# A change to a kernel

A Trainium2 kernel in raw Bass. Each change is traced through the code before it is run; then its result is given, and at the end why.

## The inputs

From the reference program:

~~~python
kernel_name = 'mk_perceiver_d4_seqx_r4_8d9d63'
~~~

The reference program's inputs, by name, type and shape:

~~~text
x: float32 [16, 64, 256]
ctx_1024: float32 [16, 1601, 256]
mask_Bx1x1xS2_fk0: float32 [16, 1, 1, 1601]
mask_BxS2_ik0: int32 [16, 1601]
L0_xattn_Wq: float32 [256, 256]
L0_xattn_bq: float32 [256]
L0_xattn_Wk: float32 [256, 256]
L0_xattn_bk: float32 [256]
L0_xattn_Wv: float32 [256, 256]
L0_xattn_bv: float32 [256]
L0_xattn_Wo: float32 [256, 256]
L0_xattn_bo: float32 [256]
L0_attn_qkv_w: float32 [768, 256]
L0_attn_proj_w: float32 [256, 256]
L0_attn_proj_b: float32 [256]
L0_attn_slopes: float32 [16]
L0_ffn_gate_w: float32 [64, 256]
L0_ffn_gate_bias: float32 [64]
L0_ffn_Wg: float32 [64, 176, 256]
L0_ffn_Wu: float32 [64, 176, 256]
L0_ffn_Wd: float32 [64, 256, 176]
L0_ffn_Sg: float32 [352, 256]
L0_ffn_Su: float32 [352, 256]
L0_ffn_Sd: float32 [256, 352]
L1_xattn_Wq: float32 [256, 256]
L1_xattn_bq: float32 [256]
L1_xattn_Wk: float32 [256, 256]
L1_xattn_bk: float32 [256]
L1_xattn_Wv: float32 [256, 256]
L1_xattn_bv: float32 [256]
L1_xattn_Wo: float32 [256, 256]
L1_xattn_bo: float32 [256]
L1_attn_Wq: float32 [256, 1024]
L1_attn_Wk: float32 [256, 1024]
L1_attn_Wv: float32 [256, 1024]
L1_attn_Wo: float32 [1024, 256]
L1_ffn_fast_b: float32 [16, 16]
L1_ffn_w_fc: float32 [1024, 256]
L1_ffn_w_proj: float32 [256, 1024]
L1_ffn_u: float32 [1024, 16]
L1_ffn_v: float32 [16, 256]
L1_ffn_gate: float32 []
L2_xattn_Wq: float32 [256, 256]
L2_xattn_bq: float32 [256]
L2_xattn_Wk: float32 [256, 256]
L2_xattn_bk: float32 [256]
L2_xattn_Wv: float32 [256, 256]
L2_xattn_bv: float32 [256]
L2_xattn_Wh: float32 [256, 256]
L2_xattn_bh: float32 [256]
L2_attn_lower_bound: float32 [256]
L2_attn_W_in: float32 [256, 768]
L2_attn_b_in: float32 [768]
L2_attn_W_out: float32 [256, 256]
L2_attn_b_out: float32 [256]
L2_attn_gamma: float32 [256]
L2_attn_beta: float32 [256]
L2_ffn_router_w: float32 [256, 14]
L2_ffn_w1: float32 [14, 256, 512]
L2_ffn_b1: float32 [14, 512]
L2_ffn_w2: float32 [14, 512, 256]
L2_ffn_b2: float32 [14, 256]
L3_xattn_Wq: float32 [256, 256]
L3_xattn_bq: float32 [256]
L3_xattn_Wk: float32 [256, 256]
L3_xattn_bk: float32 [256]
L3_xattn_Wv: float32 [256, 256]
L3_xattn_bv: float32 [256]
L3_xattn_Wo: float32 [256, 256]
L3_xattn_bo: float32 [256]
L3_attn_Wq: float32 [256, 256]
L3_attn_bq: float32 [256]
L3_attn_Wk: float32 [256, 256]
L3_attn_bk: float32 [256]
L3_attn_Wv: float32 [256, 256]
L3_attn_bv: float32 [256]
L3_ffn_W1: float32 [1024, 256]
L3_ffn_b1: float32 [1024]
L3_ffn_W2: float32 [256, 1024]
L3_ffn_b2: float32 [256]
L3_ffn_scale: float32 []
~~~

## The kernel

This version passes the check below. Parts that the changes do not touch are left out, as marked.

~~~python
from collections import namedtuple
from contextlib import ExitStack, contextmanager
import numpy as np
import concourse.bass as bass
from concourse import mybir
F32 = mybir.dt.float32
I32 = mybir.dt.int32
F32R = mybir.dt.float32r
ALU = mybir.AluOpType
ACT = mybir.ActivationFunctionType
AX = mybir.AxisListType
P = 128
B, S, D = 16, 64, 256
TOK = B * S
# ... lines 15 to 17 left out
CTX = 1601
HEADS = 16
PAIRS = HEADS // 2
KEY_TILES = -(-CTX // P)
# ... lines 22 to 25 left out
def stage(nc, names):
    sems = [nc.alloc_semaphore(f"{n}_{nc.next_id()}") for n in names.split()]
# ... lines 28 to 32 left out
def spread(ap, shape):
    return ap.to_broadcast(list(shape))
class Net:
    def __init__(self, nc, dram, ctx):
        self.nc, self.dram = nc, dram
        self.ctx = ctx
# ... lines 39 to 41 left out
        self.narrow = self.actT
        self.ident = self.sb("ident", [P, P])
        self.stack2 = self.sb("stack2", [P, S])
# ... lines 45 to 51 stand in the diff
        self.next_in = nc.alloc_semaphore("next_in")
        self.next_count = 0
        self.cleared = nc.alloc_semaphore("cleared")
        whole = [ctx.enter_context(nc.psum_tensor(f"banks{i}", [P, 2048], F32)) for i in range(2)]
        self.quads = [q[:].rearrange("p (j n) -> p j n", j=4) for q in whole]
# ... lines 57 to 63 left out
    def sb(self, name, shape, dt=F32, ctx=None):
        return (ctx or self.ctx).enter_context(self.nc.sbuf_tensor(name, shape, dt))
    def load_next(self, sp, w, bias, into=None):
        sp.dma_start((into or self.next_w)[:], self.dram[w].rearrange("(c p) n -> p c n", p=P)).then_inc(self.next_in, 16)
        self.next_count += 16
        if bias:
            sp.dma_start(self.next_b[:], spread(self.dram[bias], (P, D))).then_inc(self.next_in, 16)
            self.next_count += 16
    def load_keys(self, sp, wk):
        sp.dma_start(self.next_w[:], self.dram[wk].rearrange("(c p) n -> p c n", p=P)).then_inc(self.next_in, 16)
        first = self.narrow[:].rearrange("p c n -> p (c n)")[:, 0:CTX]
        sp.dma_start(first, self.dram["ctxT"][0, 1]).then_inc(self.next_in, 16)
# ... lines 76 to 78 left out
def load_all(net):
    nc, d = net.nc, net.dram
    with stage(nc, "loaded eps_set") as (block, loaded, eps_set):
        @block.sync
        def _(sp):
            sp.dma_start(net.x[:], d["x"].rearrange("(t p) n -> p t n", p=P)).then_inc(loaded, 16)
# ... lines 85 to 92 stand in the diff
            nc.vector.memset(net.ones[:], 1.0).then_inc(eps_set, 1)
            dve.wait_ge(eps_set, 2)
def norm(net, tag, src, gamma, beta, ahead):
    nc, d = net.nc, net.dram
    with ExitStack() as mem, stage(nc, "chain stats_ready std_ready xn_ready turned taken cols") as (
# ... lines 98 to 123 left out
        def _(act):
            act.wait_ge(stats_ready, TILES)
            nc.scalar.activation(std[:], mv[:, :, 1], ACT.Sqrt, bias=net.eps[:, 0:1]).then_inc(std_ready, 1)
            act.wait_ge(cols, 32)
            for t in range(TILES):
                act.wait_ge(turned, t + 1)
                for c in range(KC):
                    last = nc.scalar.activation(net.xnT[:, c, t * P:(t + 1) * P], net.bank(t % 8)[:, c * P:(c + 1) * P],
                                                ACT.Identity, scale=gb[:, c:c + 1], bias=gb[:, KC + c:KC + c + 1])
# ... lines 133 to 140 left out
                last.then_inc(turned, 1)
Add = namedtuple("Add", "w bias chunks src w_sb ahead", defaults=(KC, None, None, True))
Query = namedtuple("Query", "w bias wk mask m_rows")
# ... lines 144 to 153 stand in the diff
        stats = net.sb(tag + "_stats", [P, TILES, 6], ctx=mem)
        mv = net.sb(tag + "_mv", [P, TILES, 2], ctx=mem)
        std = net.sb(tag + "_std", [P, TILES], ctx=mem)
        rstd = net.sb(tag + "_rstd", [P, TILES], ctx=mem)
        if xn is None:
            xn = net.sb(tag + "_xn", [P, TILES, D], ctx=mem)
        warm = net.sb(tag + "_warm", [P, 1], ctx=mem)
        mask = query.mask if query else None
        if query:
            wq = net.sb(tag + "_wq", [P, KC, D], ctx=mem)
# ... lines 164 to 170 stand in the diff
        MASK_AT = 1
        if query:
            @block.sync
            def _(sp):
                sp.dma_start(wq[:], d[query.w].rearrange("(c p) n -> p c n", p=P)).then_inc(wq_in, 16)
                sp.dma_start(col[:], d[query.bias]).then_inc(wq_in, 16)
                if mask:
# ... lines 178 to 186 stand in the diff
            def _(pool):
                pool.wait_ge(net.next_in, net.next_count)
                for t in range(TILES):
                    nc.gpsimd.tensor_tensor(net.x[:, t, :], net.x[:, t, :], net.next_b[:], ALU.add).then_inc(biased, 1)
        @block.tensor
        def _(pe):
# ... lines 193 to 201 left out
            for t in range(TILES + LEAD):
                if add and t < TILES:
                    if t >= 4:
                        pe.wait_ge(added, t - 3)
# ... lines 206 to 223 left out
        def _(dve):
            for t in range(TILES + 1):
# ... lines 226 to 233 left out
                if t < TILES:
                    if add:
                        dve.wait_ge(added, t + 1)
                    nc.vector.bn_stats(stats[:, t, :], net.x[:, t, :]).then_inc(stats_ready, 1)
                if t:
                    dve.wait_ge(rstd_ready, t)
                    nc.vector.tensor_scalar(xn[:, t - 1, :], net.x[:, t - 1, :], mv[:, t - 1, 0:1], rstd[:, t - 1:t],
                                            ALU.subtract, ALU.mult).then_inc(xn_ready, 1)
# ... lines 242 to 244 left out
                if mask and t == MASK_AT:
                    dve.wait_ge(mask_in, 16)
                    if mask == "mask_f32":
                        nc.vector.tensor_scalar(m[:], m[:], -1e9, None, ALU.mult).then_inc(m_full, 1)
                    else:
                        nc.vector.tensor_scalar(m[:], m[:].bitcast(I32), 0.0, -3e38, ALU.is_equal, ALU.mult).then_inc(m_full, 1)
# ... lines 251 to 259 stand in the diff
                                            ALU.add, ALU.mult).then_inc(q_ready, 1)
                dve.wait_ge(q_ready, 4)
        @block.scalar
        def _(act):
            def deviation(t):
                act.wait_ge(var_ready, t + 1)
                nc.scalar.activation(std[:, t:t + 1], mv[:, t, 1:2], ACT.Sqrt, bias=net.eps[:, 0:1]).then_inc(std_ready, 1)
            def take(t):
                act.wait_ge(turned, t + 1)
                nc.scalar.activation(net.xnT[:, :, t * P:(t + 1) * P], turns[t].rearrange("p (c n) -> p c n", c=KC),
                                     ACT.Copy).then_inc(taken, 1)
            nc.scalar.activation(warm[:], net.eps[:, 0:1], ACT.Sqrt)
            for t in range(TILES + LEAD):
                if t >= LEAD:
# ... lines 274 to 294 stand in the diff
    EVEN = CTX + CTX % 2
# ... lines 296 to 307 stand in the diff
        wl = net.sb(tag + "_wl", [P, 2, KC, D], F32R, ctx=mem)
        col = net.sb(tag + "_bk", [P, KC], ctx=mem)
        bvb = net.sb(tag + "_bv", [P, D], ctx=mem)
        raw = net.sb(tag + "_raw", [P, CTX], ctx=mem)
        ch = net.sb(tag + "_ch", [P, 2, KC, EVEN], F32R, ctx=mem)
        cl = net.sb(tag + "_cl", [P, 2, KC, EVEN], F32R, ctx=mem)
        kT = net.sb(tag + "_kT", [P, KC, CTX], ctx=mem)
        v = net.sb(tag + "_v", [P, 2, KEY_TILES, PAIRS * WINDOW], ctx=mem)
# ... lines 316 to 322 stand in the diff
        z = net.sb(tag + "_z", [P, 4, 32], F32R, ctx=mem)
        nm = net.sb(tag + "_nmT", [P, 2, P], F32R, ctx=mem)
# ... lines 325 to 328 left out
        sets = [[net.bank(4 * n + j) for j in range(4)] for n in range(2)]
        zero = net.sb(tag + "_zero", [P, CLEAR_TILES * D], ctx=mem) if clear is not None else None
        raw_v = first_p[:].rearrange("p j t q -> p (j t q)")[:, 0:KC * D].rearrange("p (c f) -> p c f", c=KC)
        even_raw, first_raw = (buf[:].rearrange("p c n -> p (c n)")[:, 0:CTX] for buf in (net.xnT, net.actT))
# ... lines 333 to 351 left out
        def shifted(k):
            return k % 4 == 3 and 0 <= k // 4 + 1 < B * KC
        def weighed(k):
            return k % 2 == 0 and 0 <= k // 2 - 1 < 2 * B * KC
# ... lines 356 to 359 left out
        @block.sync
        def _(sp):
# ... lines 362 to 376 stand in the diff
            sp.wait_ge(low_done, 2)
            load_context(1, 0)
            sp.wait_ge(wk_low, 1)
            net.load_next(sp, *ahead)
            if clear is not None:
                sp.wait_ge(zero_set, 1)
            for b in range(B - 2):
                for k in range(KC):
# ... lines 385 to 391 stand in the diff
                        rows = clear[n * CLEAR_TILES * P:(n + 1) * CLEAR_TILES * P, :].rearrange("(p j) n -> p (j n)", p=P)
# ... lines 393 to 400 stand in the diff
                nc.gpsimd.memset(v[:, u].rearrange("p t (h w) -> p (t h) w", w=WINDOW)[:, :, 16:32], 1.0).then_inc(sums_set, 1)
            pool.wait_ge(low_done, 2)
            for b in range(1, B):
                for k in range(KC):
                    pool.wait_ge(high_done, 2 * b + k + 1)
                    nc.gpsimd.tensor_tensor(cl[:, b % 2, k, 0:CTX], staged(b, k), ch[:, b % 2, k, 0:CTX],
                                            ALU.subtract).then_inc(low_done, 1)
        @block.tensor
        def _(pe):
            def wait_copied(k):
                if keyed(k):
                    pe.wait_ge(k_taken, k + CYCLES + 1)
                else:
                    if scored(k):
                        pe.wait_ge(exp_done, 4 * k + 4)
                    if shifted(k):
                        pe.wait_ge(nm_ready, k // 4 + 2)
# ... lines 418 to 421 left out
            def wait_exp(k, banks):
                if scored(k):
                    pe.wait_ge(exp_done, 4 * k + banks)
            def scores(k):
                b, c, g = place(k)
                u, mine = b % 2, sets[k % 2]
                if g == 0:
# ... lines 429 to 445 stand in the diff
                        r = slice(32 * j, 32 * j + 32)
                        last = nc.tensor.matmul(mine[j][0:n, (t - lo) * P:(t - lo + 1) * P], kT[r, c, t * P:t * P + n],
                                                qb[r, u, c], start=False, stop=True, skip_group_check=True)
                last.then_inc(s_full, 1)
            def maxima(k):
                b, c, g = place(k + 5)
# ... lines 452 to 470 stand in the diff
                u, c, bank = half // KC % 2, half % KC, sets[k % 2][0]
                lo, hi = PARTS[part]
                for e in range(2):
                    for t in range(lo, hi):
                        w = P if t < KEY_TILES - 1 else LAST_KEYS
                        for j in range(4):
                            at = (4 * c + j) * WINDOW + 16 * e
                            last = nc.tensor.matmul(bank[32 * j:32 * j + 32, e * S:(e + 1) * S], v[0:w, u, t, at:at + 32],
                                                    probabilities(j, t, t + 1)[0:w, 0, e * S:(e + 1) * S],
                                                    start=(t == lo), stop=(t == hi - 1))
                last.then_inc(pv_full, 1)
            def project_v(k):
                n = k + 4
                u, bank = n // CYCLES % 2, sets[k % 2][value_bank(k)]
                if n == 0:
                    pe.wait_ge(wv_low, 1)
                lo, hi = VALUE_TILES[n % CYCLES]
# ... lines 488 to 494 left out
            def project_k(k):
# ... lines 496 to 499 left out
                lo, hi = KEYS[g]
# ... lines 501 to 506 left out
            def cycle(k):
# ... lines 508 to 516 left out
                if weighed(k):
                    wait_exp(k, 1)
                    if not scored(k):
                        pe.wait_ge(exp_done, 4 * TOTAL)
# ... lines 521 to 526 left out
                if shifted(k):
                    wait_exp(k, 4)
                    pe.wait_ge(z_ready, k // 4 + 2)
                    nc.tensor.transpose(sets[k % 2][3][:, 0:P], z[:].rearrange("p j r -> p (j r)").bitcast(F32),
                                        net.ident[:]).then_inc(z_turned, 1)
                if keyed(k):
                    wait_exp(k, 1 + key_bank(k))
# ... lines 534 to 540 stand in the diff
        @block.vector
        def _(dve):
            def take_max(k):
# ... lines 544 to 551 stand in the diff
                dve.wait_ge(max_done, unit + 1)
                nc.vector.tensor_reduce(negmax[:], pm[:, c], AX.X, ALU.max, negate=True).then_inc(z_step, 1)
                dve.wait_ge(z_step, 2 * half + 1)
                nc.vector.tensor_copy(z[:, :, 2], negmax[:]).then_inc(z_step, 1)
                dve.wait_ge(z_step, 2 * half + 2)
                nc.vector.tensor_tensor(z[:, :, 3], negmax[:], z[:, :, 2], ALU.subtract).then_inc(z_ready, 1)
            def take_weighed(k):
                n = k // 2 - 1
                half, part = n // 2, n % 2
                c, bank = half % KC, sets[k % 2][0]
                mine = acc[:, c].rearrange("p e s -> p (e s)")
                dve.wait_ge(pv_full, n + 1)
                if part == 0:
                    if half >= KC:
                        dve.wait_ge(o_step, 6 * (half // KC))
                    nc.vector.tensor_copy(mine, bank[:, 0:2 * S]).then_inc(o_taken, 1)
# ... lines 568 to 570 left out
            def take_v(k):
                n = k + 4
                u, bank = n // CYCLES % 2, sets[k % 2][value_bank(k)]
                lo, hi = VALUE_TILES[n % CYCLES]
                dve.wait_ge(v_full, n + 1)
                for t in range(lo, hi):
                    w = P if t < KEY_TILES - 1 else LAST_KEYS
                    heads = v[0:w, u, t].rearrange("p (h x f) -> p h x f", x=3, f=16)[:, :, 0:3:2]
                    ins = nc.vector.tensor_tensor(
# ... lines 580 to 602 left out
            def take_q(b):
                for e in range(2):
                    nc.vector.tensor_scalar(qb[:, b % 2, :, e * S:(e + 1) * S], qT[:, :, b * S:(b + 1) * S],
                                            net.parity[:, 12 + e:13 + e], None, ALU.mult).then_inc(q_staged, 1)
            def cycle(k):
# ... lines 608 to 616 left out
                if b >= 1 and c == 0 and g == 1:
                    divide(b - 1)
                if 1 <= b < B - 1 and c == 0 and g == 2:
# ... lines 620 to 628 stand in the diff
            take_q(1)
            dve.wait_ge(wk_high, 1)
            nc.vector.tensor_tensor(wl[:, 0], net.next_w[:], wh[:, 0], ALU.subtract).then_inc(wk_low, 1)
            for n, k in enumerate((1, 0)):
                dve.wait_ge(high_done, n + 1)
# ... lines 634 to 639 stand in the diff
            dve.wait_ge(out_ready, B)
        @block.scalar
        def _(act):
# ... lines 643 to 648 stand in the diff
            def split_high(b, k):
                act.wait_ge(raw_in[k], 16 * b + 16 * (1 - k))
                nc.scalar.activation(ch[:, b % 2, k, 0:CTX], staged(b, k), ACT.Copy).then_inc(high_done, 1)
            def take_shift(k):
                act.wait_ge(z_turned, k // 4 + 2)
                nc.scalar.activation(nm[:, (k // 4 + 1) % KC], sets[k % 2][3][:, 0:P], ACT.Copy).then_inc(nm_ready, 1)
            def take_keys(k):
                _, c, g = place(k)
                lo, hi = KEYS[g]
                act.wait_ge(k_full, k + CYCLES + 1)
                nc.scalar.activation(kT[:, c, lo:hi], sets[k % 2][key_bank(k)][:, 0:hi - lo], ACT.Identity,
                                     bias=col[:, c:c + 1]).then_inc(k_taken, 1)
            def cycle(k):
# ... lines 662 to 664 left out
                if c == 1 and g in (0, 2) and b + 2 < B:
# ... lines 666 to 670 left out
            act.wait_ge(net.next_in, first_in)
            nc.scalar.activation(wh[:, 0], net.next_w[:], ACT.Copy).then_inc(wk_high, 1)
            nc.scalar.activation(ch[:, 0, 1, 0:CTX], staged(0, 1), ACT.Copy).then_inc(high_done, 1)
# ... lines 674 to 679 stand in the diff
def self_attention(net, tag, width, chunks, wts, extra_bias, ahead):
    with ExitStack() as mem:
        F = chunks * P
        qT = net.sb(tag + "_qT", [P, chunks, TOK], ctx=mem)
        kT = net.sb(tag + "_kT", [P, chunks, TOK], ctx=mem)
        if len(wts) == 5:
            rotary_computed(net, tag, chunks, wts, (qT, kT))
        else:
            rotary_moved(net, tag, chunks, wts, (qT, kT))
        attend_pairs(net, tag, width, chunks, wts[-1], extra_bias, qT, kT, ahead)
# ... lines 690 to 731 left out
def rotary_moved(net, tag, chunks, wts, outs):
# ... lines 733 to 736 left out
    RING = 3
    names = "wq_in wk_in tab_in full raw_ready multiplied turned_done rotated " + " ".join(f"swapped{r}" for r in range(RING))
    with ExitStack() as mem, stage(nc, names) as (
# ... lines 740 to 743 left out
        swap = net.sb(tag + "_swap", [P, RING, TOK], ctx=mem)
# ... lines 745 to 804 left out
def attend_pairs(net, tag, width, chunks, wv, extra_bias, qT, kT, ahead):
# ... lines 806 to 811 left out
    with ExitStack() as mem, stage(nc, names) as (
# ... lines 813 to 825 left out
        if extra_bias == "alibi":
            slopes = net.sb(tag + "_slopes", [P, HEADS], ctx=mem)
            bias = net.sb(tag + "_bias", [P, HEADS, S], ctx=mem)
# ... lines 829 to 984 left out
def causal_attention(net, tag):
# ... lines 986 to 988 left out
    with ExitStack() as mem, stage(nc, names) as (
# ... lines 990 to 993 left out
        cols = net.sb(tag + "_cols", [P, 2, KC], ctx=mem)
        bvb = net.sb(tag + "_bv", [P, D], ctx=mem)
        mask = net.sb(tag + "_mask", [P, P], ctx=mem)
# ... lines 997 to 1112 left out
        def _(act):
            def take(h):
                for i, n in enumerate((1, 0)):
                    for c in range(KC):
                        m = 2 * i + c
                        act.wait_ge(qk_full, 4 * h + m + 1)
                        nc.scalar.activation(qk[:, n, c, h * HALF:(h + 1) * HALF], net.bank(m), ACT.Identity,
                                             bias=cols[:, n, c:c + 1]).then_inc(qk_ready, 1)
# ... lines 1121 to 1132 left out
    shape = (P, TILES * n * n)
# ... lines 1134 to 1143 left out
def route_groups(net, tag, score, left):
    nc, d = net.nc, net.dram
    E, G, K = 64, 8, 8
    with ExitStack() as mem, stage(nc, "w_in logits sig chain rw_ready") as (
# ... lines 1148 to 1177 left out
        def _(dve):
# ... lines 1179 to 1186 left out
            for t in range(TILES):
                for g in range(G):
                    ins = nc.vector.max(top[:, t, g], choice[:, t, g * 8:(g + 1) * 8])
# ... lines 1190 to 1197 left out
            for t in range(TILES):
                ins = nc.vector.max(best[:, t], choice[:, t])
            link(ins)
            for t in range(TILES):
                ins = nc.vector.match_replace(left[:, t], best[:, t], choice[:, t], -3e38)
# ... lines 1203 to 1211 left out
def routed_experts(net, tag, xn, score, mask, x_rows, y_rows):
    nc, d = net.nc, net.dram
    E, K = 64, 8
    GU, HID = 352, 88
    WIDTH = KC * GU + 2 * D
    SLOTS = 7
    LOAD, X_RING = 8, 3
    STORE, Y_RING = 4, 2
    RING = 16
    SHARED = 2 * TILES
# ... lines 1222 to 1228 left out
    with ExitStack() as mem, stage(nc, names) as (
# ... lines 1230 to 1234 left out
        stored, back = sems[:Y_RING], sems[Y_RING:]
        before = net.sb(tag + "_before", [P, P], ctx=mem)
        const = net.sb(tag + "_const", [P, 9], ctx=mem)
        pre = net.sb(tag + "_pre", [P, TILES + 1, E], ctx=mem)
# ... lines 1239 to 1263 left out
        cum, count = net.bank(0), net.bank(1)
# ... lines 1265 to 1484 left out
def top1_experts(net, tag, xn, x_rows, y_rows):
    nc, d = net.nc, net.dram
    E, FC = 14, 4
    o_2, o_b1, o_b2 = KC * FC * P, KC * FC * P + FC * D, KC * FC * P + FC * D + FC
    SLOTS = 6
    PART = 7
# ... lines 1491 to 1494 left out
    with ExitStack() as mem, stage(nc, names) as (
# ... lines 1496 to 1499 left out
        before = net.sb(tag + "_before", [P, P], ctx=mem)
# ... lines 1501 to 1505 left out
        first = net.sb(tag + "_first", [P, TILES], ctx=mem)
        mask = net.sb(tag + "_mask", [P, TILES, E], ctx=mem)
        mine = net.sb(tag + "_mine", [P, E], ctx=mem)
        pre = net.sb(tag + "_pre", [P, TILES, E], ctx=mem)
# ... lines 1510 to 1531 left out
        cum, count = net.bank(7)[:, 0:E], net.bank(7)[:, E:2 * E]
# ... lines 1533 to 1669 left out
        def _(act):
# ... lines 1671 to 1673 left out
            for n in range(TOP1_TILES // PART):
                rows = x_rows[n * PART * P:(n + 1) * PART * P, :].rearrange("(j p) n -> p j n", p=P)
                act.dma_start(xt[:, n * PART:(n + 1) * PART], rows).then_inc(x_in[n], 16)
            for j in range(TOP1_TILES):
# ... lines 1678 to 1680 left out
                for c in range(FC):
                    ins = nc.scalar.activation(h[:, j % 2, c], h_ps[j % 2][:, c * P:(c + 1) * P], ACT.Gelu,
                                               bias=w[:, j % SLOTS, o_b1 + c:o_b1 + c + 1])
# ... lines 1684 to 1689 left out
def ternary_hidden(net, tag, wprT):
    nc, d = net.nc, net.dram
    R = 16
    MAGIC = 12582912.0
# ... lines 1694 to 1696 left out
    with ExitStack() as mem, stage(nc, names) as (
# ... lines 1698 to 1716 left out
        def _(sp):
            for n, name in enumerate(("L1_ffn_w_fc", "L1_ffn_w_proj")):
                rows = d[name].rearrange("(t p) n -> p t n", p=P)
# ... lines 1720 to 1727 left out
        def _(dve):
# ... lines 1729 to 1733 left out
            def rounded(n, h):
# ... lines 1735 to 1740 left out
                for t in range(s.start, s.stop):
                    ins = nc.vector.tensor_scalar(q[n][:, t], w[n][:, t], rs[n][:, t:t + 1], MAGIC, ALU.mult, ALU.add)
# ... lines 1743 to 1828 left out
def scan_mixer(net, tag, y):
# ... lines 1830 to 1833 left out
    with ExitStack() as mem, stage(nc, names) as (
# ... lines 1835 to 1883 left out
        def _(act):
            act.wait_ge(tables_in, 32)
            for n in range(12):
                c, tok = FORGET_FIRST[n // 2], slice((n % 2) * HALF, (n % 2 + 1) * HALF)
                act.wait_ge(made, n + 1)
                nc.scalar.activation(net.actT[:, c, tok], net.bank(n % 8), ACT.Silu if c < 2 else ACT.Sigmoid,
                                     bias=bcols[:, c:c + 1]).then_inc(taken, 1)
# ... lines 1891 to 1944 left out
def lora_ffn(net, tag, out):
# ... lines 1946 to 1948 left out
    with ExitStack() as mem, stage(nc, names) as (
# ... lines 1950 to 2038 left out
        def _(pe):
            def hidden(h, g):
# ... lines 2041 to 2053 left out
                for x in range(4):
                    c = 4 * g + x
                    rows = slice(32 * x, 32 * x + 32)
                    nc.tensor.matmul(hidden_bank(h, g, x), e1[rows, h].rearrange("p i d -> p (i d)")[:, c * P:(c + 1) * P],
                                     c1[rows, h], start=False, stop=True).then_inc(made, 1)
            def gates(h):
                pe.wait_ge(taken, 8 * h + 8)
                for r in range(4):
                    for c in range(KC):
                        for q in range(4):
                            t = 4 * h + q
                            rows = slice(32 * q, 32 * q + 32)
# ... lines 2066 to 2069 left out
            def outputs(h):
# ... lines 2071 to 2073 left out
                for q in range(4):
                    t = 4 * h + q
                    rows = slice(32 * q, 32 * q + 32)
# ... lines 2077 to 2116 left out
        def _(act):
            act.wait_ge(table_in, 80)
            for h in range(2):
                for c in range(8):
                    act.wait_ge(made, 8 * h + c + 1)
                    nc.scalar.activation(net.actT[:, c, h * HALF:(h + 1) * HALF], hidden_bank(h, c // 4, c % 4), ACT.Gelu,
                                         bias=b1[:, c:c + 1]).then_inc(taken, 1)
def heads_reshaped(net, tag, scratch):
    nc, d = net.nc, net.dram
    names = "turned taken stored loaded turned_back taken_back"
    with ExitStack() as mem, stage(nc, names) as (block, turned, taken, stored, loaded, turned_back, taken_back):
# ... lines 2128 to 2153 left out
        def _(act):
            for t in range(TILES):
                act.wait_ge(turned, t + 1)
                nc.scalar.activation(a[:, t, :], net.bank(t)[:, 0:D], ACT.Copy).then_inc(taken, 1)
            for t in range(TILES):
                act.wait_ge(turned_back, t + 1)
                nc.scalar.activation(net.actT[:, 0:KC, t * P:(t + 1) * P],
                                     net.bank(t)[:, 0:D].rearrange("p (c n) -> p c n", c=KC), ACT.Copy).then_inc(taken_back, 1)
def program(nc, dram, out, only=None):
    with ExitStack() as ctx:
        net = Net(nc, dram, ctx)
        scratch = nc.dram_tensor("heads_scratch", (B, HEADS, S, 16), F32, kind="Internal").ap()
# ... lines 2166 to 2183 stand in the diff
            xn = net.sb("nf0_xn", [P, TILES, D], ctx=mem)
            refresh(net, "nf0", add=Add("L0_proj", "L0_proj_b"), xn=xn)
            score, mask = (net.sb(n, [P, TILES, 64], ctx=mem) for n in ("r0_score", "r0_mask"))
# ... lines 2187 to 2193 stand in the diff
            self_attention(net, "a1", 64, 8, ["L1_q", "L1_k", "L1_v"], "band", ("L1_attn_Wo", None, wo))
            refresh(net, "nf1", add=Add("L1_attn_Wo", None, 8, None, wo))
        with net.eight_chunks("act_f1"), ExitStack() as mem:
# ... lines 2197 to 2203 stand in the diff
            y = net.sb("mix_y", [P, TILES, D], ctx=mem)
            scan_mixer(net, "sm", y)
            norm(net, "ny2", y, "L2_attn_gamma", "L2_attn_beta", ("L2_attn_W_out", "L2_attn_b_out"))
        with ExitStack() as mem:
            xn = net.sb("nf2_xn", [P, TILES, D], ctx=mem)
# ... lines 2209 to 2215 stand in the diff
        with net.eight_chunks("act_f3"):
            lora_ffn(net, "lf", out)
# ... lines 2218 to 2220 left out
CLEAR_TILES = 8
CLEARS = -(-ROUTED_TILES // CLEAR_TILES)
TOP1_TILES = (TOK + 14 * (P - 1)) // P
def _columns(v, chunks):
    return np.ascontiguousarray(v.reshape(chunks, P).T)
# ... lines 2226 to 2232 left out
def _rotated(w, head_dim):
    shape = w.shape
    w = w.reshape(shape[0], -1, 2, head_dim // 2)
    return np.ascontiguousarray(w[:, :, ::-1, :].reshape(shape))
def arrange(a):
    f = np.float32
    o = {"x": np.ascontiguousarray(a["x"].reshape(TOK, D))}
    T = lambda m: np.ascontiguousarray(m.T)
    row = lambda v: np.ascontiguousarray(v.reshape(1, -1))
# ... lines 2242 to 2251 stand in the diff
    for l, wo, bo in ((0, "Wo", "bo"), (1, "Wo", "bo"), (2, "Wh", "bh"), (3, "Wo", "bo")):
        pre = f"L{l}_xattn_"
        for w in ("Wq", "Wk", "Wv", wo):
            o[pre + w] = np.ascontiguousarray(a[pre + w]) if l == 1 else T(a[pre + w])
        for v in ("bq", "bk"):
            o[pre + v] = _columns(a[pre + v], KC)
        o[pre + "bv"], o[pre + bo] = row(a[pre + "bv"]), row(a[pre + bo])
    qkv = T(a["L0_attn_qkv_w"])
    o["L0_q"], o["L0_k"], o["L0_v"] = (np.ascontiguousarray(qkv[:, n * D:(n + 1) * D]) for n in range(3))
# ... lines 2261 to 2285 left out
    def by_expert(gate, up, down):
# ... lines 2287 to 2289 left out
        rows = down.transpose(0, 2, 1).reshape(n, 2, 88, D).transpose(0, 2, 1, 3).reshape(n, 88, -1)
# ... lines 2291 to 2338 left out
~~~

## The check

Each version is built for the chip and then run in the instruction-level simulator with its race detector on. The run must end, and the outputs must be finite and agree with the reference within bounds. A version can fail by a data race, a semaphore race, a deadlock, NaN or inf, wrong values, a read of memory that it has not written, or a refusal by the build. The simulator fills memory that was never written with NaN and refuses most reads of bytes that still belong to an earlier tile.

## Change 1, to the kernel above

~~~diff
--- before.py
+++ after.py
@@ -45,7 +45,6 @@
         self.ones = self.sb("ones", [P, P])
         self.parity = self.sb("parity", [P, 14])
         self.eps = self.sb("eps", [P, 1])
-        self.swap = self.sb("swap", [P, P])
         self.qT = self.sb("qT", [P, KC, TOK])
         self.next_w = self.sb("next_w", [P, KC, D])
         self.next_b = self.sb("next_b", [P, D])
@@ -85,8 +84,7 @@
             sp.dma_start(net.ident[:], d["ident"]).then_inc(loaded, 16)
             sp.dma_start(net.stack2[:], d["stack2"]).then_inc(loaded, 16)
             sp.dma_start(net.parity[:], d["parity"]).then_inc(loaded, 16)
-            sp.dma_start(net.swap[:], d["swap16"]).then_inc(loaded, 16)
-            sp.wait_ge(loaded, 80)
+            sp.wait_ge(loaded, 64)
         @block.vector
         def _(dve):
             nc.vector.memset(net.eps[:], EPS).then_inc(eps_set, 1)
@@ -144,10 +142,10 @@
 def refresh(net, tag, add=None, query=None, xn=None):
     nc, d = net.nc, net.dram
     names = ("made biased added stats_ready var_ready std_ready rstd_ready xn_ready turned taken wq_in mask_in q_full "
-             "bias_scaled q_ready m_full m_high m_low stored")
+             "bias_scaled q_ready m_full stored")
     with ExitStack() as mem, stage(nc, names) as (
             block, made, biased, added, stats_ready, var_ready, std_ready, rstd_ready, xn_ready, turned, taken, wq_in,
-            mask_in, q_full, bias_scaled, q_ready, m_full, m_high, m_low, stored):
+            mask_in, q_full, bias_scaled, q_ready, m_full, stored):
         if add:
             src = add.src or net.actT
             w = add.w_sb or net.next_w
@@ -164,7 +162,6 @@
             col = net.sb(tag + "_bq", [P, KC], ctx=mem)
             scaled = net.sb(tag + "_bqs", [P, 1], ctx=mem)
             m = net.sb(tag + "_mf", [B, CTX], ctx=mem) if mask else None
-            m_parts = net.sb(tag + "_mhl", [B, 2, CTX], F32R, ctx=mem) if mask else None
         sums = [net.bank(t % 4)[:, 0:D] for t in range(TILES)]
         turns = [net.bank(4 + t % 4)[:, 0:D] for t in range(TILES)]
         LEAD = 3
@@ -178,9 +175,8 @@
                     sp.dma_start(m[:].bitcast(I32) if mask == "mask_int" else m[:], d[mask]).then_inc(mask_in, 16)
                 net.load_keys(sp, query.wk)
                 if mask:
-                    sp.wait_ge(m_high, 1)
-                    sp.wait_ge(m_low, 1)
-                    sp.dma_start(query.m_rows, m_parts[:].bitcast(F32)).then_inc(stored, 16)
+                    sp.wait_ge(m_full, 1)
+                    sp.dma_start(query.m_rows, m[:]).then_inc(stored, 16)
                     sp.wait_ge(stored, 16)
         if add and add.bias:
             @block.gpsimd
@@ -251,9 +247,6 @@
             if query:
                 dve.wait_ge(wq_in, 32)
                 nc.vector.tensor_scalar(scaled[:], col[:, 1:2], 0.25, None, ALU.mult).then_inc(bias_scaled, 1)
-                if mask:
-                    dve.wait_ge(m_high, 1)
-                    nc.vector.tensor_tensor(m_parts[:, 1], m[:], m_parts[:, 0], ALU.subtract).then_inc(m_low, 1)
                 for h in range(2):
                     dve.wait_ge(q_full, 2 * h + 1)
                     nc.vector.tensor_scalar(net.qT[:, 0, h * HALF:(h + 1) * HALF], net.bank(2 * h), col[:, 0:1], 0.25,
@@ -274,21 +267,17 @@
                     take(t - LEAD)
                 if t < TILES:
                     deviation(t)
-                if mask and t == MASK_AT + LEAD:
-                    act.wait_ge(m_full, 1)
-                    nc.scalar.activation(m_parts[:, 0], m[:], ACT.Copy).then_inc(m_high, 1)
             if query:
                 act.wait_ge(bias_scaled, 1)
                 for h in range(2):
                     act.wait_ge(q_full, 2 * h + 2)
                     nc.scalar.activation(net.qT[:, 1, h * HALF:(h + 1) * HALF], net.bank(2 * h + 1), ACT.Identity,
                                          scale=0.25, bias=scaled[:, 0:1]).then_inc(q_ready, 1)
-def cross_attention(net, tag, wk, bk, wv, bv, qT, m_rows, ahead, clear=None):
+def cross_attention(net, tag, wk, bk, wv, bv, qT, mask, m_rows, ahead, clear=None):
     nc, d = net.nc, net.dram
-    masked = m_rows is not None
-    PADDED = KEY_TILES * P
+    masked = mask is not None
     WINDOW = 48
-    GROUPS = [(0, 4), (4, 7), (7, 10), (10, 13)]
+    GROUPS = [(0, 3), (3, 7), (7, 10), (10, 13)] if masked else [(0, 4), (4, 7), (7, 10), (10, 13)]
     KEYS = [(lo * P, min(hi * P, CTX)) for lo, hi in GROUPS]
     CYCLES = 8
     TOTAL = B * CYCLES
@@ -296,12 +285,12 @@
     VALUE_TILES = [(0, 1), (1, 3), (3, 5), (5, 7), (7, 8), (8, 10), (10, 11), (11, 13)]
     FIRST = GROUPS[1][1]
     PARTS = [(0, FIRST), (FIRST, KEY_TILES)]
-    names = ("wv_in bias_in raw_in0 raw_in1 wk_high wk_low wv_high wv_low high_done low_done pad_set mask_in0 mask_in1 zero_set side_set shift_set "
+    names = ("wv_in bias_in raw_in0 raw_in1 wk_high wk_low wv_high wv_low high_done low_done pad_set mask_in0 mask_in1 zero_set cols_in cols_ready shift_set "
              "sums_set q_staged m_full max_done z_step z_ready z_turned nm_ready s_full exp_done k_full k_taken v_full "
              "v_taken pv_full o_taken o_step out_ready")
     with ExitStack() as mem, stage(nc, names) as (
             block, wv_in, bias_in, raw_in0, raw_in1, wk_high, wk_low, wv_high, wv_low, high_done, low_done, pad_set, mask_in0, mask_in1,
-            zero_set, side_set, shift_set, sums_set, q_staged, m_full, max_done, z_step, z_ready, z_turned, nm_ready, s_full,
+            zero_set, cols_in, cols_ready, shift_set, sums_set, q_staged, m_full, max_done, z_step, z_ready, z_turned, nm_ready, s_full,
             exp_done, k_full, k_taken, v_full, v_taken, pv_full, o_taken, o_step, out_ready):
         raw_in, mask_in = (raw_in0, raw_in1), (mask_in0, mask_in1)
         wh = net.sb(tag + "_wh", [P, 2, KC, D], F32R, ctx=mem)
@@ -316,7 +305,9 @@
         first_p = net.sb(tag + "_pe", [P, 4, FIRST, P], ctx=mem)
         second_p = net.sb(tag + "_pl", [P, 4, KEY_TILES - FIRST, P], ctx=mem)
         qb = net.sb(tag + "_q", [P, 2, KC, P], ctx=mem)
-        side = net.sb(tag + "_side", [P, 2, PADDED], F32R, ctx=mem) if masked else None
+        shade = net.sb(tag + "_shade", [P, 2, CTX], ctx=mem) if masked else None
+        m_cols = net.sb(tag + "_mcols", [P, B, KEY_TILES], ctx=mem) if masked else None
+        added = net.sb(tag + "_added", [P, 4, 4 * P], ctx=mem) if masked else None
         ones_r = net.sb(tag + "_ones", [P, P], F32R, ctx=mem)
         pm = net.sb(tag + "_pm", [P, 2, 4, 4], ctx=mem)
         negmax = net.sb(tag + "_nm", [P, 4], ctx=mem)
@@ -362,15 +353,14 @@
             def load_context(b, k):
                 sp.dma_start(staged(b, k), d["ctxT"][bass.ds(b, 1), k].rearrange("o p n -> p (o n)")).then_inc(raw_in[k], 16)
             def load_masks(b, u):
-                rows = m_rows[bass.ds(b, 1)].rearrange("o r n -> r (o n)")
-                for j in range(4):
-                    sp.dma_start(side[32 * j:32 * j + 2, u, 0:CTX].bitcast(F32), rows).then_inc(mask_in[u], 16)
+                sp.dma_start(shade[:, u], spread(m_rows[b:b + 1], (P, CTX))).then_inc(mask_in[u], 16)
             load_context(0, 0)
             sp.dma_start(raw_v, d[wv].rearrange("(c p) n -> p c n", p=P)).then_inc(wv_in, 16)
             sp.dma_start(col[:], d[bk]).then_inc(bias_in, 16)
             sp.dma_start(bvb[:], spread(d[bv], (P, D))).then_inc(bias_in, 16)
             if masked:
-                sp.wait_ge(side_set, 1)
+                raw_cols = m_cols[:].rearrange("p b t -> p (b t)")
+                sp.dma_start(raw_cols.bitcast(I32) if mask == "mask_int" else raw_cols, d[mask + "_cols"]).then_inc(cols_in, 16)
                 load_masks(0, 0)
                 load_masks(1, 1)
             load_context(1, 1)
@@ -385,7 +375,7 @@
                     sp.wait_ge(low_done, 2 * b + k + 3)
                     load_context(b + 2, k)
                 if masked:
-                    sp.wait_ge(s_full, CYCLES * b + CYCLES)
+                    sp.wait_ge(max_done, CYCLES * b + CYCLES)
                     load_masks(b + 2, b % 2)
                 if clear is not None:
                     for n in range(b * CLEARS // (B - 2), (b + 1) * CLEARS // (B - 2)):
@@ -393,8 +383,6 @@
                         sp.dma_start(rows, zero[:]).then_inc(net.cleared, 16)
         @block.gpsimd
         def _(pool):
-            if masked:
-                nc.gpsimd.memset(side[:].bitcast(F32), 1.0).then_inc(side_set, 1)
             if clear is not None:
                 nc.gpsimd.memset(zero[:], 0.0).then_inc(zero_set, 1)
             for u in range(2):
@@ -429,17 +417,10 @@
                     pe.wait_ge(nm_ready, 2 * b + c + 1)
                 lo, hi = GROUPS[g]
                 shift = nm[:, c].unsqueeze(1)
-                if masked:
-                    for t in range(lo, hi):
-                        for j in range(4):
-                            r = slice(32 * j, 32 * j + 4)
-                            nc.tensor.matmul(mine[j][:, (t - lo) * P:(t - lo + 1) * P], side[r, u, t * P:(t + 1) * P],
-                                             nm[r, c], start=(t == lo), stop=True, skip_group_check=(t > lo))
-                else:
-                    for j in range(4):
-                        r = slice(32 * j, 32 * j + 4)
-                        nc.tensor.matmul(mine[j][:, 0:(hi - lo) * P].rearrange("p (t q) -> p t q", q=P), ones_r[r],
-                                         spread(shift[r], (4, hi - lo, P)), start=True, stop=True)
+                for j in range(4):
+                    r = slice(32 * j, 32 * j + 4)
+                    nc.tensor.matmul(mine[j][:, 0:(hi - lo) * P].rearrange("p (t q) -> p t q", q=P), ones_r[r],
+                                     spread(shift[r], (4, hi - lo, P)), start=True, stop=True)
                 for t in range(lo, hi):
                     n = P if t < KEY_TILES - 1 else LAST_KEYS
                     for j in range(4):
@@ -452,19 +433,11 @@
                 u, into = b % 2, sets[1 - k % 2]
                 if c == 0 and g == 0:
                     pe.wait_ge(q_staged, 2 * b + 2)
-                    if masked:
-                        pe.wait_ge(mask_in[u], 32 * (b - u) + 64)
                     pe.wait_ge(k_taken, CYCLES * b + 1)
                 lo, hi = KEYS[g]
-                if masked:
-                    even = hi + hi % 2
-                    for j in range(4):
-                        r = slice(32 * j, 32 * j + 2)
-                        nc.tensor.matmul(into[j][:, 0:even - lo], ones_r[r], side[r, u, lo:even], start=True, stop=True)
                 for j in range(4):
                     r = slice(32 * j, 32 * j + 32)
-                    last = nc.tensor.matmul(into[j][:, 0:hi - lo], qb[r, u, c], kT[r, c, lo:hi], start=not masked, stop=True,
-                                            skip_group_check=masked)
+                    last = nc.tensor.matmul(into[j][:, 0:hi - lo], qb[r, u, c], kT[r, c, lo:hi], start=True, stop=True)
                 last.then_inc(m_full, 1)
             def weigh(k):
                 half, part = (k // 2 - 1) // 2, (k // 2 - 1) % 2
@@ -534,7 +507,7 @@
                     project_k(k)
             pe.wait_ge(wk_low, 1)
             pe.wait_ge(pad_set, 2)
-            pe.wait_ge(shift_set, 2 + masked)
+            pe.wait_ge(shift_set, 2)
             pe.wait_ge(sums_set, 2)
             for k in range(-CYCLES, TOTAL + 1):
                 cycle(k)
@@ -544,8 +517,19 @@
                 unit = k + 5
                 b, c, g = place(unit)
                 lo, hi = KEYS[g]
+                if masked and c == 0 and g == 0:
+                    dve.wait_ge(mask_in[b % 2], 16 * (b // 2) + 16)
                 dve.wait_ge(m_full, unit + 1)
-                nc.vector.tensor_reduce(pm[:, c, :, g], net.quads[1 - k % 2][:, :, 0:hi - lo], AX.X, ALU.max).then_inc(max_done, 1)
+                if masked:
+                    if unit:
+                        dve.wait_ge(max_done, unit)
+                    for j in range(4):
+                        ins = nc.vector.tensor_tensor_reduce(added[:, j, 0:hi - lo], sets[1 - k % 2][j][:, 0:hi - lo], shade[:, b % 2, lo:hi],
+                                                             1.0, -3.4e38, ALU.add, ALU.max, pm[:, c, j, g:g + 1])
+                    ins.then_inc(max_done, 1)
+                else:
+                    nc.vector.tensor_reduce(pm[:, c, :, g], net.quads[1 - k % 2][:, :, 0:hi - lo], AX.X,
+                                            ALU.max).then_inc(max_done, 1)
                 if g < 3:
                     return
                 half = 2 * b + c
@@ -620,9 +604,6 @@
                     take_q(b + 1)
             nc.vector.tensor_copy(ones_r[:], net.ones[:]).then_inc(shift_set, 1)
             nc.vector.memset(z[:].bitcast(F32), 0.0).then_inc(shift_set, 1)
-            if masked:
-                dve.wait_ge(shift_set, 2)
-                nc.vector.memset(z[:, :, 0:2].bitcast(F32), 1.0).then_inc(shift_set, 1)
             nc.vector.memset(ch[:, :, :, CTX:EVEN].bitcast(F32), 0.0).then_inc(pad_set, 1)
             nc.vector.memset(cl[:, :, :, CTX:EVEN].bitcast(F32), 0.0).then_inc(pad_set, 1)
             take_q(0)
@@ -634,6 +615,11 @@
                 nc.vector.tensor_tensor(cl[:, 0, k, 0:CTX], staged(0, k), ch[:, 0, k, 0:CTX], ALU.subtract).then_inc(low_done, 1)
             dve.wait_ge(wv_high, 1)
             nc.vector.tensor_tensor(wl[:, 1], raw_v, wh[:, 1], ALU.subtract).then_inc(wv_low, 1)
+            if masked:
+                dve.wait_ge(cols_in, 16)
+                raw_cols = m_cols[:].bitcast(I32) if mask == "mask_int" else m_cols[:]
+                ops = (0.0, -3e38, ALU.is_equal, ALU.mult) if mask == "mask_int" else (-1e9, None, ALU.mult)
+                nc.vector.tensor_scalar(m_cols[:], raw_cols, *ops).then_inc(cols_ready, 1)
             dve.wait_ge(bias_in, 32)
             for k in range(-CYCLES, TOTAL + 2):
                 cycle(k)
@@ -643,6 +629,15 @@
             def exponents(k):
                 lo, hi = GROUPS[k % 4]
                 act.wait_ge(s_full, k + 1)
+                if masked:
+                    for first, count in ((0, 1), (1, 1), (2, 2)):
+                        banks = slice(first, first + count)
+                        for t in range(lo, hi):
+                            into = first_p[:, banks, t] if t < FIRST else second_p[:, banks, t - FIRST]
+                            ins = nc.scalar.activation(into, net.quads[k % 2][:, banks, (t - lo) * P:(t - lo + 1) * P], ACT.Exp,
+                                                       bias=m_cols[:, k // CYCLES, t:t + 1])
+                        ins.then_inc(exp_done, count)
+                    return
                 for j in range(4):
                     nc.scalar.activation(probabilities(j, lo, hi).rearrange("p t q -> p (t q)"),
                                          sets[k % 2][j][:, 0:(hi - lo) * P], ACT.Exp).then_inc(exp_done, 1)
@@ -674,6 +669,8 @@
             split_high(0, 0)
             act.wait_ge(wv_in, 16)
             nc.scalar.activation(wh[:, 1], raw_v, ACT.Copy).then_inc(wv_high, 1)
+            if masked:
+                act.wait_ge(cols_ready, 1)
             act.wait_ge(bias_in, 32)
             for k in range(-CYCLES, TOTAL):
                 cycle(k)
@@ -2166,18 +2163,18 @@
         routed_x, routed_y = (nc.dram_tensor(n, (CLEARS * CLEAR_TILES * P, D), F32, kind="Internal").ap()
                               for n in ("routed_x", "routed_y"))
         x_rows, y_rows = (nc.dram_tensor(n, (TOP1_TILES * P, D), F32, kind="Internal").ap() for n in ("x_rows", "y_rows"))
-        m_rows = nc.dram_tensor("mask_rows", (B, 2, CTX), F32, kind="Internal").ap()
+        m_rows = nc.dram_tensor("mask_rows", (B, CTX), F32, kind="Internal").ap()
         load_all(net)
         def query(layer, mask=None):
             pre = f"L{layer}_xattn_"
             return Query(pre + "Wq", pre + "bq", pre + "Wk", mask, m_rows)
-        def xattn(layer, wo, bo, masked, clear=None):
+        def xattn(layer, wo, bo, mask, clear=None):
             pre = f"L{layer}_xattn_"
             cross_attention(net, f"x{layer}", pre + "Wk", pre + "bk", pre + "Wv", pre + "bv", net.qT,
-                            m_rows if masked else None, (pre + wo, pre + bo), clear)
+                            mask, m_rows, (pre + wo, pre + bo), clear)
             return Add(pre + wo, pre + bo)
         refresh(net, "nx0", query=query(0))
-        out_of_cross = xattn(0, "Wo", "bo", False, routed_x)
+        out_of_cross = xattn(0, "Wo", "bo", None, routed_x)
         refresh(net, "na0", add=out_of_cross)
         self_attention(net, "a0", 16, 2, ["L0_q", "L0_qr", "L0_k", "L0_kr", "L0_v"], "alibi", ("L0_proj", "L0_proj_b"))
         with ExitStack() as mem:
@@ -2187,7 +2184,7 @@
             route_groups(net, "r0", score, mask)
             routed_experts(net, "e0", xn, score, mask, routed_x, routed_y)
         refresh(net, "nx1", query=query(1, "mask_f32"))
-        out_of_cross = xattn(1, "Wo", "bo", True)
+        out_of_cross = xattn(1, "Wo", "bo", "mask_f32")
         refresh(net, "na1", add=out_of_cross)
         with net.eight_chunks("act_a1"), ExitStack() as mem:
             wo = net.sb("pa1_w", [P, 8, D], ctx=mem)
@@ -2197,7 +2194,7 @@
             wprT = net.sb("wprT", [P, 8, D], ctx=mem)
             ternary_hidden(net, "th", wprT)
             refresh(net, "nx2", add=Add(None, None, 8, None, wprT, False), query=query(2))
-        out_of_cross = xattn(2, "Wh", "bh", False)
+        out_of_cross = xattn(2, "Wh", "bh", None)
         heads_reshaped(net, "xr2", scratch)
         refresh(net, "na2", add=out_of_cross)
         with net.eight_chunks("act_mix"), ExitStack() as mem:
@@ -2209,7 +2206,7 @@
             refresh(net, "nf2", add=Add("L2_attn_W_out", "L2_attn_b_out", KC, net.xnT), xn=xn)
             top1_experts(net, "e2", xn, x_rows, y_rows)
         refresh(net, "nx3", query=query(3, "mask_int"))
-        out_of_cross = xattn(3, "Wo", "bo", True)
+        out_of_cross = xattn(3, "Wo", "bo", "mask_int")
         refresh(net, "na3", add=out_of_cross)
         causal_attention(net, "a3")
         refresh(net, "nf3")
@@ -2242,10 +2239,12 @@
     o["ctxT"] = np.ascontiguousarray(a["ctx_1024"].transpose(0, 2, 1).reshape(B, KC, P, CTX))
     o["mask_f32"] = np.ascontiguousarray(a["mask_Bx1x1xS2_fk0"].reshape(B, CTX))
     o["mask_int"] = np.ascontiguousarray(a["mask_BxS2_ik0"])
+    for name in ("mask_f32", "mask_int"):
+        padded = np.pad(o[name], ((0, 0), (0, KEY_TILES * P - CTX)))
+        o[name + "_cols"] = np.ascontiguousarray(padded.reshape(B, KEY_TILES, P).transpose(2, 0, 1).reshape(P, -1))
     o["ident"] = np.eye(P, dtype=f)
     o["stack2"] = np.concatenate([np.eye(S, dtype=f)] * 2)
     p = np.arange(P)
-    o["swap16"] = np.eye(P, dtype=f)[p ^ 16]
     o["parity"] = np.stack([(p // 16 % 2 == 0) * 0.25, (p // 16 % 2 == 1) * 0.25, (p < 64) * 0.125, (p >= 64) * 0.125]
                            + [(p // 16 == m) * 0.25 for m in range(8)]
                            + [p // 16 % 2 == 0, p // 16 % 2 == 1], 1).astype(f)
~~~

### Trace

1. Hunks in order.
- `Net`, `load_all`: `swap` and its DMA go; `loaded` wait 80 → 64.
- `refresh`: `m_high`, `m_low`, `m_parts` go; sync waits on `m_full` and stores `m` into `m_rows`.
- `cross_attention` head: `mask` argument; `PADDED` goes; masked `GROUPS` become (0,3),(3,7),(7,10),(10,13); `side_set` replaced by `cols_in`, `cols_ready`.
- Buffers: `side` goes; `shade` [P,2,CTX], `m_cols` [P,B,13], `added` [P,4,512] come.
- Sync: `load_masks` is one broadcast DMA; `m_cols` DMA; refill waits on `max_done`.
- Pool: `side` memset goes.
- PE: `scores` and `maxima` use the unmasked path; `mask_in` wait goes; `shift_set` wait is 2.
- DVE: `take_max` waits on `mask_in`, uses `tensor_tensor_reduce`; the `z[:, :, 0:2]` memset goes; `m_cols` is scaled in place.
- ACT: `exponents` per tile with bias; `cols_ready` wait.
- `program`, `arrange`: `m_rows` (B, CTX); `*_cols` inputs; `swap16` goes.

2. `load_all`. Four DMAs remain (x, ident, stack2, parity): 4 × 16 = 64, so the wait is the full count. Is `net.swap` still read? The `swap` in `rotary_moved` is a local `tag + "_swap"` buffer. No printed line uses `net.swap`; most of the rotary code is left out.

3. `refresh` store. DVE scales `m` at `t == MASK_AT` after `mask_in` 16 and increments `m_full` once. Sync waits `m_full` 1, stores [B, CTX] into (B, CTX), and waits `stored` 16 before the stage ends. The removed waits (`m_high`, `m_low`) guarded only `m_parts`. Names: 18 in the string, 18 after `block`. In `cross_attention` one name became two in both lists at the same position.

4. New groups. KEYS = (0,384), (384,896), (896,1280), (1280,1601); widths 384, 512, 384, 321, each within a bank of 512 and within `added`'s 512. `FIRST = GROUPS[1][1]` is still 7, so `first_p`, `second_p` and `PARTS` keep their shapes. Does the wider group 1 collide with another use of a bank? `project_k`, `project_v` and `weigh` reuse whole banks after `wait_exp`, which counts banks, not columns. `project_k` writes `hi - lo` ≤ 512 columns. The bodies are partly left out.

5. `mask_in` counts. Each `load_masks` adds 16 to `mask_in[u]`. Batch b is load number b//2 + 1 on slot b%2. Wait `16 * (b // 2) + 16`: b=0 → 16, b=1 → 16, b=2 → 32, b=15 → 128 (eight loads on slot 1). Can a later load meet the wait early? Load b+2 is issued after `max_done` ≥ 8b+8, that is after all units of batch b, which come after batch b's wait. Only one DMA is in flight per semaphore.

6. Overwrite of `shade`. `max_done` rises once per unit, `unit = k + 5`; batch b owns units 8b..8b+7. For b=0 the wait is 8, for b=13 it is 112. The increment rides on the j=3 instruction of the last unit; the Trainium skill, page "PSUM — Partial Sum Buffer", states that the VectorE and ScalarE queues are strict FIFO and that an attached increment fires on completion. All reads of `shade[:, b%2]` are covered by that count.

7. Deadlock from the moved wait? At trip b sync needs `low_done` 2b+k+3, loads context b+2, then waits `max_done` 8b+8. The old wait, `s_full` 8b+8, was met at k = 8b+7; the new one is met at k = 8b+2, earlier. DVE needs the mask of b+2 at unit 8b+16 (k = 8b+11). Trip b's earlier waits need pool's low split of batch b+1, unchanged, and `project_k` for batch b+1 consumes that same split from k = 8b on. No cycle forms.

8. `take_max`, masked. Unit 0: `mask_in[0]` 16, `m_full` 1, no `max_done` wait; writes `added[:, j, 0:384]` and `pm[:, 0, j, 0]`. Unit 1 waits `max_done` 1, which orders the rewrite of `added` behind unit 0. The four instructions write disjoint j slices. At g=3, `wait_ge(max_done, unit + 1)` precedes the reduce over `pm[:, c]`, all four g written. The rewrite of `pm[:, c]` eight units later follows the `z_step` waits of intervening halves. Operands: one tensor from PSUM, one from SBUF, which is the one PSUM input permitted; output fp32 in SBUF. The Trainium skill does not give the signature of `tensor_tensor_reduce`; read as out, in0, in1, scale, seed, op0, op1, accumulator, it forms max(score + mask) seeded at -3.4e38, which is a finite fp32 (limit 3.4028e38). Its builder checks are not printed.

9. `scores`. `z` is zero except columns 2 and 3; `nm` rows 32j..32j+3 are 0, 0, hi, lo. `ones_r[r]` against the spread shift writes −max into all 128 partitions with `start=True`, once per bank, then the key matmuls add. With the ones memset gone, rows 0 and 1 add zero. `shift_set` now has two increments (`ones_r`, `z`), equal to the wait of 2. `maxima` has a single `start=True` matmul per bank.

10. `exponents`. Partitions of the score banks are keys, so `m_cols[p, b, t]` must be mask[b, 128t+p]. `arrange`: reshape (B,13,P), transpose (2,0,1) → (P,B,13), flattened "(b t)", matching the DMA view. `k // CYCLES` is b. `quads[k % 2]` holds banks 4n..4n+3, as `sets[n]`. Shapes: [P,count,128] on both sides. `exp_done` rises 1, 1, 2: values 4k+1, 4k+2, 4k+4. `wait_exp(k, 3)` is met at 4k+4, when banks 2 and 3 are both read; banks 0 and 1 map exactly. Does a wait for an odd value jumped over count as ambiguous? Only one increment on one engine crosses it. The early `return` skips only the unmasked loop as printed; the line above `lo, hi` is unchanged. Writes into `first_p`/`second_p` cover the same regions per cycle, apart from tile 3 moving from g=0 to g=1, later and so further behind the `weigh` of part 0 that read it.

11. `m_cols`. DMA → `cols_in` 16 → DVE in place → `cols_ready` 1 → ACT waits before its cycles. Every element is written by the DMA.

12. Values. Masked key: score − max − 3e38 or −1e9 → exp 0. Padded keys in tile 12 (partitions 65..127): PSUM holds −max. For `mask_int` pad 0 gives −3e38, exp 0. For `mask_f32` the bias is 0, giving exp(−max), as in the unmasked layers; it overflows only if max < −88, or if a whole row is masked, and `weigh` reads `[0:w]` only. With a fractional f32 mask, max is near −1e9·m; is −max + score then accurate? PSUM would hold a large value and lose the score; the old code held mask and shift in the same accumulator. The mask's values are not printed; with 0/1 values the case does not arise.

13. Space. `side` was 2×1664×4 = 13312 B. New: `shade` 12808, `m_cols` 832, `added` 8192 = 21832. Less `swap` 512: net +8008 B in masked layers. Layer 0 carries `zero`, 8×256×4 = 8192 B, with `swap`, and no masks. Masked new = base + 21832 − 512 against old masked base + 13312: 8 KB higher. Known buffers: `ch`, `cl` 51264; `v` 39936; `kT` 12808; `raw` 6404; probabilities 26624; `wh`, `wl` 8192; small ones about 8400; mask 21832; total about 175500. Persistent: `qT` 8192, x, `xnT`, `actT` about 24576, others about 4500; sum about 212700 B, near 207.7 KiB against about 208 KiB. Lines 39–41 and 325–328 are left out, so the exact total cannot be formed; the estimate barely fits.

14. Weighing. No certain fault appears. Open risks: the builder's acceptance of `tensor_tensor_reduce`, the tight SBUF total, and values under a non-binary f32 mask. The riskiest new access is the refill of `shade`, closed by `sp.wait_ge(max_done, CYCLES * b + CYCLES)`. The forecast is a pass.

Verdict before the run: it passes the check (chance of passing: 62 in 100).

### Result

The version passed the check. It also gave the right result on a Trainium2 chip.

## Why change 1 passed

A near version failed with a data race:

~~~text
RaceCondition: Single-core race (core 0)
WRITE(x1_added) without proper synchronization with prior op WRITE(x1_added) which is DVE instruction #1531, but this WRITE is only synchronized with DVE instructions through #1530.
[cut]
~~~

From that version to this one:

~~~diff
--- before.py
+++ after.py
@@ -46,5 +46,4 @@
         self.parity = self.sb("parity", [P, 14])
         self.eps = self.sb("eps", [P, 1])
-        self.swap = self.sb("swap", [P, P])
         self.qT = self.sb("qT", [P, KC, TOK])
         self.next_w = self.sb("next_w", [P, KC, D])
@@ -86,6 +85,5 @@
             sp.dma_start(net.stack2[:], d["stack2"]).then_inc(loaded, 16)
             sp.dma_start(net.parity[:], d["parity"]).then_inc(loaded, 16)
-            sp.dma_start(net.swap[:], d["swap16"]).then_inc(loaded, 16)
-            sp.wait_ge(loaded, 80)
+            sp.wait_ge(loaded, 64)
         @block.vector
         def _(dve):
@@ -310,5 +308,5 @@
         shade = net.sb(tag + "_shade", [P, 2, CTX], ctx=mem) if masked else None
         m_cols = net.sb(tag + "_mcols", [P, B, KEY_TILES], ctx=mem) if masked else None
-        added = net.sb(tag + "_added", [P, 4 * P], ctx=mem) if masked else None
+        added = net.sb(tag + "_added", [P, 4, 4 * P], ctx=mem) if masked else None
         ones_r = net.sb(tag + "_ones", [P, P], F32R, ctx=mem)
         pm = net.sb(tag + "_pm", [P, 2, 4, 4], ctx=mem)
@@ -524,6 +522,8 @@
                 dve.wait_ge(m_full, unit + 1)
                 if masked:
+                    if unit:
+                        dve.wait_ge(max_done, unit)
                     for j in range(4):
-                        ins = nc.vector.tensor_tensor_reduce(added[:, 0:hi - lo], sets[1 - k % 2][j][:, 0:hi - lo], shade[:, b % 2, lo:hi],
+                        ins = nc.vector.tensor_tensor_reduce(added[:, j, 0:hi - lo], sets[1 - k % 2][j][:, 0:hi - lo], shade[:, b % 2, lo:hi],
                                                              1.0, -3.4e38, ALU.add, ALU.max, pm[:, c, j, g:g + 1])
                     ins.then_inc(max_done, 1)
@@ -2246,5 +2246,4 @@
     o["stack2"] = np.concatenate([np.eye(S, dtype=f)] * 2)
     p = np.arange(P)
-    o["swap16"] = np.eye(P, dtype=f)[p ^ 16]
     o["parity"] = np.stack([(p // 16 % 2 == 0) * 0.25, (p // 16 % 2 == 1) * 0.25, (p < 64) * 0.125, (p >= 64) * 0.125]
                            + [(p // 16 == m) * 0.25 for m in range(8)]
~~~

The fragile place is `added`, the scratch output of the new `tensor_tensor_reduce` in `take_max`. No printed line reads it, but VectorE writes it four times per unit. The message supplies the race detector's rule: two VectorE writes to the same bytes need a wait or an explicit drain between them; queue order does not count.

In the near version `added` was `[P, 4 * P]` and every `j` wrote `added[:, 0:hi - lo]`. Only the last of the four carried `then_inc(max_done, 1)`, and no wait stood between them. The message names `x1_added`, the first masked layer: a write synchronized only through #1530, after a write at #1531. The pair is likely `j = 0` and `j = 1` of unit 0.

The split of `added` closes it; the removal of `swap` in the same diff touches no access to `added`. `[P, 4, 4 * P]` with `added[:, j, 0:hi - lo]` makes the four writes of a unit disjoint. `dve.wait_ge(max_done, unit)` holds each unit's rewrite until the last instruction of the previous unit has completed. A version with the split but without that wait: not run.

The Trainium skill, page "VectorE: DVE Perf Modes", measures stale reads for a same-engine read after write; it does not measure write after write. This version's right result on the chip was shown by its own run.

The trace in hindsight. The forecast was right. Step 8 decided it with "disjoint j slices"; the near version lacked these and the `max_done` wait. Step 14 named the `shade` refill as riskiest instead; the near run points at `added`.

Step 3 is false: "18 in the string, 18 after `block`". Both lists hold 17; the match holds.

Steps 2, 4 and 7 rested on left-out lines, step 8 on a guessed signature, step 13 on guessed sizes of persistent buffers. The pass settles the builder's acceptance of `tensor_tensor_reduce`, the SBUF fit, no remaining use of `net.swap`, and the accuracy under these inputs' masks, whose values step 12 could not read.

To carry over. When a change adds a VectorE instruction whose main output is only scratch, check that repeated writes to that scratch go to disjoint slices or sit behind a wait or an explicit drain that covers the earlier write.
